# A change to a kernel

A Trainium2 kernel in Tile for eight cores. Each change is traced through the code before it is run; then its result is given, and at the end why.

## The inputs

From the reference program:

~~~python
kernel_name = 'mk_pixart_resid_d1_seqx_r8_bc4d80'
~~~

The reference program's inputs, by name, type and shape, before any split over the cores:

~~~text
x: bfloat16 [16, 128, 128]
ctx_1024: bfloat16 [16, 128, 128]
cond_1024: bfloat16 [16, 128]
L0_xcond_fusion_W: bfloat16 [128, 256]
L0_xcond_fusion_b: bfloat16 [128]
L0_xcond_ln_gamma: bfloat16 [128]
L0_xcond_ln_beta: bfloat16 [128]
L0_ffn_Wq: bfloat16 [128, 128]
L0_ffn_bq: bfloat16 [128]
L0_ffn_Wk: bfloat16 [128, 128]
L0_ffn_bk: bfloat16 [128]
L0_ffn_Wv: bfloat16 [128, 128]
L0_ffn_bv: bfloat16 [128]
L0_ffn_Wo: bfloat16 [128, 128]
L0_ffn_bo: bfloat16 [128]
L0_ffn_router_w: bfloat16 [128, 1]
L0_ffn_router_b: bfloat16 [1]
L0_ffn_W1: bfloat16 [4, 128, 512]
L0_ffn_b1: bfloat16 [4, 512]
L0_ffn_W2: bfloat16 [4, 512, 128]
L0_ffn_b2: bfloat16 [4, 128]
L0_ffn_ln1_g: bfloat16 [128]
L0_ffn_ln1_b: bfloat16 [128]
L0_ffn_ln2_g: bfloat16 [128]
L0_ffn_ln2_b: bfloat16 [128]
~~~

## The kernel

This version passes the check below.

~~~python
import numpy as np
import ml_dtypes
from concourse import mybir
ACT = mybir.ActivationFunctionType
OP = mybir.AluOpType
AX = mybir.AxisListType
BF = mybir.dt.bfloat16
F16 = mybir.dt.float16
F32 = mybir.dt.float32
I32 = mybir.dt.int32
P = 128
EPS = 1e-5
NB = 2
BIG = 1e30
_CORES = ("core_a", "core_b", "hbm")
def input_shard_spec():
    return {"x": (_CORES, None, None)}
R_COND, R_GAM, R_BET, R_FB, R_BV, R_BO, R_RW, R_G1, R_B1, R_B2 = 0, 4, 5, 6, 7, 8, 9, 10, 11, 12
NA, NBV = 6, 7
NV = NA + NBV
def _consts():
    eye = np.eye(P, dtype=np.float32)
    cen = eye - 1.0 / P
    return np.concatenate([eye, cen, -cen], 1).astype(np.float16)
def _consts2():
    t = np.zeros((P, 3 * P), np.float32)
    t[0, 0:P] = 1.0
    for c in range(2):
        t[c, P + c * P:P + (c + 1) * P] = 1.0
    return t.astype(np.float16)
def _masks():
    t = np.zeros((P, 4, P), np.float32)
    for e in range(4):
        t[e, e] = -BIG
    return t.reshape(P, 4 * P).astype(ml_dtypes.bfloat16)
def _chunksel():
    t = np.zeros((P, 4, P), np.float32)
    for c in range(4):
        t[32 + c, c] = 1.0
    return t.reshape(P, 4 * P).astype(ml_dtypes.bfloat16)
def _headmask():
    t = np.zeros((P, 4, P), np.float32)
    for p in range(P):
        t[p, (p % 64) // 16] = 1.0
    return t.reshape(P, 4 * P).astype(ml_dtypes.bfloat16)
def _consts32():
    t = np.zeros((P, 8), np.float32)
    t[:4, 4] = [0, 1, 2, 3]
    return t
HOPS = {"PA": 197, "PD": 197, "DP": 176, "AP": 163, "AD": 152, "DA": 152, "DD": 127, "AA": 127, "AG": 61, "DG": 68,
        "GD": 70, "GA": 70, "GP": 110, "PP": 0, "GG": 60, "PG": 150}
class Sched:
    def __init__(self):
        self.free = {}
        self.events = {}
        self.units = {}
        self.fill = lambda f, st, dur: None
    def start(self, s, eng):
        return max(s[0] + (HOPS.get(s[4] + eng, 110) if s[4] else 0), self.free.get(eng, 0))
    def pick(self, s):
        y = s[1]
        if y[0] == "X":
            return min(((e, d) for e, d in y[1]), key=lambda o: self.start(s, o[0]) + o[1])
        return (y[1], y[2]) if y[0] == "F" else y
    def run(self, gens, starts, prio):
        live = []
        for i, g in enumerate(gens):
            s = [starts[i], None, g, prio[i], None]
            if self.advance(s, None):
                live.append(s)
        while live:
            moved = False
            for s in list(live):
                y = s[1]
                if y[0] == "W" and y[1] in self.events:
                    s[0], s[4] = max(s[0], self.events[y[1]]), None
                    moved = True
                    if not self.advance(s, None):
                        live.remove(s)
            if moved:
                continue
            for s in sorted(live, key=lambda s: s[0] + s[3]):
                if s[1][0] == "Q" and self.units[s[1][1]]:
                    u = min(self.units[s[1][1]])
                    self.units[s[1][1]].remove(u)
                    if u[0] > s[0]:
                        s[0], s[4] = u[0], None
                    moved = True
                    if not self.advance(s, u[1]):
                        live.remove(s)
                    break
            if moved:
                continue
            ready = [s for s in live if s[1][0] not in "WQ"]
            s = min(ready, key=lambda s: self.start(s, self.pick(s)[0]) + s[3])
            eng, dur = self.pick(s)
            st = self.start(s, eng)
            if eng == "P":
                self.fill(self.free.get(eng, 0), st, dur)
            self.free[eng] = st + dur
            if s[1][0] != "F":
                s[0], s[4] = st + dur, eng
            if not self.advance(s, eng):
                live.remove(s)
    def advance(self, s, val):
        try:
            y = s[2].send(val)
            while y[0] in "SR":
                if y[0] == "S":
                    self.events[y[1]] = s[0] + 150
                else:
                    self.units[y[1]].append((s[0] + 150, y[2]))
                y = next(s[2])
            s[1] = y
            return True
        except StopIteration:
            return False
def kernel(tc, ins, outs):
    nc = tc.nc
    out = outs[0]
    V, S, PE, G = nc.vector, nc.scalar, nc.tensor, nc.gpsimd
    ctab = nc.inline_tensor(_consts(), "ctab")
    ctab2 = nc.inline_tensor(_consts2(), "ctab2")
    ctab32 = nc.inline_tensor(_consts32(), "ctab32")
    cmask = nc.inline_tensor(_masks(), "cmask")
    csel = nc.inline_tensor(_chunksel(), "csel")
    hsel = nc.inline_tensor(_headmask(), "hsel")
    with tc.sbuf_pool(name="w", bufs=1) as wp, tc.sbuf_pool(name="t", bufs=2) as tp, tc.psum_pool(name="ps", bufs=1) as pp:
        def bank(i, name):
            return pp.tile([P, 512], F32, name=name, tag=f"k{i}", bufs=1)
        dz = wp.tile([P, 512], F16, name="dz")
        V.memset(dz[:], 0.0)
        warm = [bank(6, "warm0"), 0]
        def dummy(n):
            if warm[0] is not None:
                PE.matmul(warm[0][:, 0:n], lhsT=dz[:, 0:P], rhs=dz[:, 0:n], start=True, stop=True)
        pe_busy = []
        def fill(f, st, dur):
            if st > 2300:
                w0 = st - 3400
                have = sum(min(e, st) - max(s, w0) for s, e in pe_busy if e > w0)
                for _ in range(max(0, min(int((1900 - have) / 62), int((st - f) * 0.65 / 62)))):
                    dummy(P)
                    pe_busy.append((f, f + 62))
                    f += 62
            pe_busy.append((st, st + dur))
        x_t = wp.tile([P, NB, P], BF, name="x_t")
        nc.sync.dma_start(out=x_t[:], in_=ins["x"].rearrange("b s h -> s b h"))
        cc = wp.tile([P, 3 * P], F16, name="cc")
        nc.scalar.dma_start(out=cc[:], in_=ctab[:])
        ident, cen, cneg = (cc[:, i * P:(i + 1) * P] for i in range(3))
        wctx = wp.tile([P, 4, P], BF, name="wctx")
        nc.sync.dma_start(out=wctx[:], in_=ins["ctx_1024"][0:4].rearrange("l h i -> h l i"))
        vA = wp.tile([NA, P], BF, name="vA")
        vB = wp.tile([NBV, P], BF, name="vB")
        def vload(eng, nm, t, r):
            src = ins[nm]
            src = src[:].unsqueeze(0) if len(src.shape) == 1 else src[:, :].rearrange("a b -> b a")
            eng.dma_start(out=t[r:r + 1, :], in_=src)
        nc.sync.dma_start(out=vA[0:4, :], in_=ins["cond_1024"][0:4, :])
        vload(nc.scalar, "L0_xcond_ln_gamma", vA, R_GAM)
        vload(nc.scalar, "L0_xcond_ln_beta", vA, R_BET)
        S.preload_act_table_set("sigmoid_and_others")
        for i, nm in enumerate(("L0_xcond_fusion_b", "L0_ffn_bv", "L0_ffn_bo", "L0_ffn_router_w", "L0_ffn_ln1_g", "L0_ffn_ln1_b", "L0_ffn_ln2_b")):
            if i >= 4:
                vload(nc.sync, nm, vB, i)
        cc2 = wp.tile([P, 3 * P], F16, name="cc2")
        nc.sync.dma_start(out=cc2[:], in_=ctab2[:])
        onesr, sel2 = cc2[:, 0:P], cc2[:, P:3 * P]
        fw = wp.tile([P, 2, P], BF, name="fw")
        nc.sync.dma_start(out=fw[:], in_=ins["L0_xcond_fusion_W"].rearrange("h (d i) -> h d i", d=2))
        wqkvo = wp.tile([P, 4, P], BF, name="wqkvo")
        for i, nm in ((3, "L0_ffn_Wo"), (0, "L0_ffn_Wq"), (1, "L0_ffn_Wk"), (2, "L0_ffn_Wv")):
            nc.sync.dma_start(out=wqkvo[:, i, :], in_=ins[nm][:, :])
        c32 = wp.tile([P, 8], F32, name="c32")
        nc.sync.dma_start(out=c32[:], in_=ctab32[:])
        qkb = wp.tile([P, 2, 8, 16], BF, name="qkb")
        V.memset(qkb[:], 0.0)
        V.memset(qkb[0:2, 1, :, 8:9], 1.0)
        nc.sync.dma_start(out=qkb[0:2, 0, :, 0:8], in_=ins["L0_ffn_bq"].rearrange("(g h d) -> g h d", g=2, h=8))
        nc.sync.dma_start(out=qkb[0:2, 1, :, 0:8], in_=ins["L0_ffn_bk"].rearrange("(g h d) -> g h d", g=2, h=8))
        hm = wp.tile([P, 4, P], BF, name="hm")
        nc.sync.dma_start(out=hm[:].rearrange("p h k -> p (h k)"), in_=hsel[:])
        rb = wp.tile([4, 1], BF, name="rb")
        nc.sync.dma_start(out=rb[:], in_=ins["L0_ffn_router_b"][:].unsqueeze(0).broadcast_to([4, 1]))
        b1m = wp.tile([P, 4, P], BF, name="b1m")
        nc.sync.dma_start(out=b1m[:].rearrange("p e f -> p (e f)"), in_=cmask[:])
        nc.sync.dma_start(out=b1m[32:36, :, :], in_=ins["L0_ffn_b1"].rearrange("e (c f) -> c e f", c=4))
        nmr = []
        for b in range(NB):
            t = wp.tile([P, 4, P], BF, name=f"nmr{b}")
            nc.sync.dma_start(out=t[:].rearrange("p e f -> p (e f)"), in_=csel[:])
            nmr.append(t)
        b2r = wp.tile([P, P], BF, name="b2r")
        G.memset(b2r[:], 0.0)
        nc.sync.dma_start(out=b2r[0:4, :], in_=ins["L0_ffn_b2"][:, :])
        g2b = wp.tile([P, P], BF, name="g2b")
        nc.sync.dma_start(out=g2b[:], in_=ins["L0_ffn_ln2_g"][:].unsqueeze(0).broadcast_to([P, P]))
        w1 = wp.tile([P, 4, 512], BF, name="w1")
        nc.sync.dma_start(out=w1[:], in_=ins["L0_ffn_W1"].rearrange("e i f -> i e f"))
        w2 = wp.tile([P, 4, 4, P], BF, name="w2")
        nc.sync.dma_start(out=w2[:], in_=ins["L0_ffn_W2"].rearrange("e (c f) h -> f e c h", c=4))
        mhalf = wp.tile([P, 2], F32, name="mhalf")
        G.memset(mhalf[:], -0.5)
        epsc = wp.tile([P, 1], F32, name="epsc")
        G.memset(epsc[:], EPS)
        rows = wp.tile([P, 3, P], F16, name="rows")
        G.memset(rows[:], 0.0)
        wpad = wp.tile([P, 2, 16, 16], BF, name="wpad")
        G.memset(wpad[:], 0.0)
        rb32 = wp.tile([4, 1], F32, name="rb32")
        nmx, va, mks = [], [], []
        for b in range(NB):
            mks.append(wp.tile([P, P], BF, name=f"mk{b}"))
            G.memset(mks[b][:], 0.0)
            nmx.append(wp.tile([P, 2, 8, 16], BF, name=f"nmx{b}"))
            G.memset(nmx[b][:], 0.0)
            va.append(wp.tile([P, 16, 9], BF, name=f"va{b}"))
            G.memset(va[b][:, :, 8:9], 1.0)
        msched = tc.manual_schedule(engines={mybir.EngineType.PE, mybir.EngineType.Activation, mybir.EngineType.DVE, mybir.EngineType.Pool})
        msched.__enter__()
        for _ in range(7):
            dummy(512)
        mvs = wp.tile([P, NB, 2], F32, name="mvs")
        vex = wp.tile([P, NB], F32, name="vex")
        rsx = wp.tile([P, NB], F32, name="rsx")
        xT = wp.tile([P, NB, P], F16, name="xT")
        xhT = wp.tile([P, NB, P], F16, name="xhT")
        wT = wp.tile([P, 4, P], BF, name="wT")
        vc = wp.tile([P, NV], F32, name="vc")
        vcb = wp.tile([P, NV], BF, name="vcb")
        nub = wp.tile([P, 4], F32, name="nub")
        gam = vc[:, R_GAM:R_GAM + 1]
        betb = vcb[:, R_BET:R_BET + 1]
        wg = wp.tile([P, 3, P], F16, name="wg")
        cg = wp.tile([P, P], F16, name="cg")
        ub = wp.tile([P, 4], F32, name="ub")
        cbr = wp.tile([P, P], F16, name="cbr")
        V.memset(cbr[:], 0.0)
        pw = bank(7, "pw")
        def xln(b):
            st = tp.tile([P, 6], F32, name=f"stx{b}")
            yield "D", 202
            V.bn_stats(out=st[:], in_=x_t[:, b, :])
            yield "D", 75
            V.bn_aggr(out=mvs[:, b, :], in_=st[:])
            yield "D", 69
            V.tensor_scalar(out=vex[:, b:b + 1], in0=mvs[:, b, 1:2], scalar1=EPS, scalar2=None, op0=OP.add)
            yield "G", 505
            G.tensor_tensor(out=rsx[:, b:b + 1], in0=vex[:, b:b + 1], in1=mhalf[:, 0:1], op=OP.pow)
            yield "S", f"xpow{b}"
            xh = tp.tile([P, P], F16, name=f"xh{b}")
            yield "D", 223
            V.tensor_scalar(out=xh[:], in0=x_t[:, b, :], scalar1=mvs[:, b, 0:1], scalar2=rsx[:, b:b + 1], op0=OP.subtract, op1=OP.mult)
            pt = bank(2 * b, f"pt{b}")
            yield "P", 110
            PE.matmul(pt[:, 0:P], lhsT=xh[:], rhs=ident, start=True, stop=True)
            yield "D", 198
            V.tensor_copy(out=xhT[:, b, :], in_=pt[:, 0:P])
            yield from layer0(b)
            yield "S", f"gates{b}"
        def prep_w0():
            yield "P", 440
            for l in range(4):
                PE.matmul(pw[:, l * P:(l + 1) * P], lhsT=wctx[:, l, :], rhs=ident, start=True, stop=True)
            yield "A", 158
            S.copy(out=wT[:, 0, :], in_=pw[:, 0:P])
            pv = bank(5, "pv")
            yield "P", 30
            PE.matmul(pv[:, 0:NA], lhsT=vA[:], rhs=ident[0:NA, 0:NA], start=True, stop=True)
            yield "D", 75
            V.tensor_copy(out=vc[:, 0:NA], in_=pv[:, 0:NA])
            yield "D", 69
            V.tensor_scalar(out=nub[:, 0:1], in0=vc[:, 0:1], scalar1=-1.0, scalar2=None, op0=OP.mult)
            yield "D", 69
            V.tensor_copy(out=vcb[:, 0:NA], in_=vc[:, 0:NA])
            yield from prep_gru()
        def prep_dma():
            yield "W", "xpow1"
            for i, nm in enumerate(("L0_xcond_fusion_b", "L0_ffn_bv", "L0_ffn_bo", "L0_ffn_router_w")):
                yield "G", 510
                vload(nc.gpsimd, nm, vB, i)
        def prep_vb():
            yield "W", "vb"
            yield "P", 30
            pv = bank(7, "pv2")
            PE.matmul(pv[:, 0:NBV], lhsT=vB[:], rhs=ident[0:NBV, 0:NBV], start=True, stop=True)
            yield "D", 75
            V.tensor_copy(out=vc[:, NA:NV], in_=pv[:, 0:NBV])
            yield "D", 69
            V.tensor_copy(out=vcb[:, NA:NV], in_=vc[:, NA:NV])
        def prep_gru():
            yield "A", 300
            S.copy(out=wT[:, 1:4, :], in_=pw[:, P:4 * P].rearrange("p (l h) -> p l h", l=3))
            yield "D", 160
            V.tensor_scalar(out=cg[:], in0=cen, scalar1=gam, scalar2=None, op0=OP.mult)
            yield "D", 230
            V.tensor_scalar(out=wg[:], in0=wT[:, 1:4, :], scalar1=gam, scalar2=None, op0=OP.mult)
            pb = bank(7, "pb")
            yield "P", 120
            for l in range(1, 4):
                PE.matmul(pb[:, l:l + 1], lhsT=wT[:, l, :], rhs=betb, start=True, stop=True)
            PE.matmul(pb[0:1, P:2 * P], lhsT=betb, rhs=cen, start=True, stop=True)
            yield "D", 70
            V.tensor_tensor(out=ub[:, 1:4], in0=pb[:, 1:4], in1=vc[:, 1:4], op=OP.add)
            yield "D", 70
            V.tensor_scalar(out=nub[:, 1:4], in0=ub[:, 1:4], scalar1=-1.0, scalar2=None, op0=OP.mult)
            yield "D", 200
            V.tensor_copy(out=cbr[0:1, :], in_=pb[0:1, P:2 * P])
            yield "S", "wgru"
        bankB = {}
        hcrF = {}
        def gates(b, d, l, pu, i):
            a = tp.tile([P, P], F32, name=f"a{b}{d}", tag=f"a{b}{d}")
            ac = tp.tile([P, P], F32, name=f"ac{b}{d}", tag=f"ac{b}{d}")
            th = tp.tile([P, P], F32, name=f"th{b}{d}", tag=f"th{b}{d}")
            nb_ = tp.tile([P, P], F32, name=f"nb{b}{d}", tag=f"nb{b}{d}")
            yield "A", 251
            S.activation(out=a[:], in_=pu, func=ACT.Sigmoid, bias=nub[:, l:l + 1], scale=-1.0)
            yield "F", "D", 135
            V.tensor_scalar(out=ac[:], in0=a[:], scalar1=1e-8, scalar2=None, op0=OP.max)
            yield "A", 251
            S.activation(out=th[:], in_=pu, func=ACT.Tanh, bias=ub[:, l:l + 1] if l else vc[:, 0:1], scale=1.0)
            yield "R", "u", i
            yield "D", 202
            V.scalar_tensor_tensor(out=nb_[:], in0=a[:], scalar=1.0, in1=th[:], op0=OP.subtract, op1=OP.mult)
            return ac, nb_
        def after(b, d, l, ac, nb_, hprev):
            g = 2 * b + d
            h = tp.tile([P, P], F16, name=f"h{b}{d}", tag=f"h{b}{d}")
            rv = slice(None, None, -1) if d else slice(None)
            pB = bankB[g]
            ft, tk = pB[:, 2 * P:3 * P], pB[:, 0:P]
            if l > 0:
                yield "F", "P", 264
                PE.matmul(ft, lhsT=cg[:], rhs=hprev[:], start=True, stop=False)
                PE.matmul(ft, lhsT=cbr[:], rhs=onesr, start=False, stop=False)
                PE.matmul(tk, lhsT=hprev[:], rhs=cg[:], start=False, stop=False)
                PE.matmul(tk, lhsT=onesr, rhs=cbr[:], start=False, stop=False)
            yield "D", 316
            V.tensor_tensor_scan(out=h[:, rv], data0=ac[:, rv], data1=nb_[:, rv], initial=0.0, op0=OP.mult, op1=OP.add)
            yield "P", 132
            PE.matmul(ft, lhsT=cneg, rhs=h[:], start=(l == 0), stop=False)
            PE.matmul(tk, lhsT=h[:], rhs=cneg, start=False, stop=True)
            jk = tp.tile([P, P + 1], BF, name=f"jk{b}{d}", tag=f"jk{b}{d}")
            ve = tp.tile([P, 1], F32, name=f"ve{b}{d}", tag=f"ve{b}{d}")
            r = tp.tile([P, 1], F16, name=f"r{b}{d}", tag=f"r{b}{d}")
            hs = tp.tile([P, P], F32, name=f"hs{b}{d}", tag=f"hs{b}{d}")
            yield "A", 251
            S.activation(out=jk[:], in_=pB[:, 0:P + 1], func=ACT.Square, scale=P ** -0.5, accum_out=ve[:])
            yield "F", "A", 158
            S.copy(out=hs[:], in_=ft)
            yield "G", 505
            G.tensor_tensor(out=r[:], in0=ve[:], in1=mhalf[:, 0:1], op=OP.pow)
            i = yield "Q", "u"
            yield "P", 66
            pu = bank(i, f"pr{b}{d}{l}")
            PE.matmul(pu[:, 0:P], lhsT=r[:, 0:1].broadcast_to([P, P]), rhs=ident, start=True, stop=True)
            hn = tp.tile([P, P], F16, name=f"hcr{b}{d}", tag=f"hcr{b}{d}")
            yield "D", 202
            V.tensor_tensor(out=hn[:], in0=pu[:, 0:P], in1=hs[:], op=OP.mult)
            if l == 3:
                yield "R", "u", i
                return hn
            if l == 0:
                yield "W", "wgru"
            yield "P", 66
            PE.matmul(pu[:, P:2 * P], lhsT=wg[:, l, :], rhs=hn[:], start=True, stop=True)
            return hn, pu[:, P:2 * P], i
        shared0 = {}
        def layer0(b):
            i = yield "Q", "u"
            yield "P", 66
            pu = bank(i, f"pu0{b}")
            PE.matmul(pu[:, 0:P], lhsT=wT[:, 0, :], rhs=xhT[:, b, :], start=True, stop=True)
            shared0[b] = yield from gates(b, 0, 0, pu[:, 0:P], i)
        def stream(b, d):
            g = 2 * b + d
            yield "W", f"gates{b}"
            if g not in bankB:
                bankB[g] = bank(g, f"pB{g}")
                V.memset(bankB[g][:, P:P + 1], float(np.sqrt(P * EPS)))
            hn, pu, i = yield from after(b, d, 0, *shared0[b], None)
            for l in range(1, 4):
                ac, nb_ = yield from gates(b, d, l, pu, i)
                if l == 3:
                    yield "S", f"tanh{g}"
                    hn = yield from after(b, d, l, ac, nb_, hn)
                else:
                    hn, pu, i = yield from after(b, d, l, ac, nb_, hn)
            hcrF[g] = hn
            yield "S", f"h{g}"
        fT = wp.tile([P, 2, P], BF, name="fT")
        fgt = wp.tile([P, 2, P], F16, name="fgt")
        fgc = wp.tile([P, 2, P], F16, name="fgc")
        fcol = wp.tile([P, 1], F16, name="fcol")
        woT = wp.tile([P, P], BF, name="woT")
        woc = wp.tile([P, P], F16, name="woc")
        def prep_late():
            pf = bank(7, "pf")
            yield "P", 352
            for d in range(2):
                PE.matmul(pf[:, d * P:(d + 1) * P], lhsT=fw[:, d, :], rhs=ident, start=True, stop=True)
                PE.matmul(pf[:, (2 + d) * P:(3 + d) * P], lhsT=fw[:, d, :], rhs=cen, start=True, stop=True)
            yield "A", 264
            S.copy(out=fT[:], in_=pf[:, 0:2 * P].rearrange("p (d h) -> p d h", d=2))
            yield "A", 358
            S.activation(out=fgc[:], in_=pf[:, 2 * P:4 * P].rearrange("p (d h) -> p d h", d=2), func=ACT.Copy, scale=gam)
            yield "D", 200
            V.tensor_scalar(out=fgt[:], in0=fT[:], scalar1=gam, scalar2=None, op0=OP.mult)
            pf2 = bank(7, "pf2")
            yield "P", 110
            PE.matmul(pf2[:, 0:P], lhsT=wqkvo[:, 3, :], rhs=ident, start=True, stop=True)
            for d in range(2):
                PE.matmul(pf2[:, P:P + 1], lhsT=fT[:, d, :], rhs=betb, start=(d == 0), stop=(d == 1))
            yield "D", 70
            V.tensor_tensor(out=fcol[:], in0=pf2[:, P:P + 1], in1=vc[:, R_FB:R_FB + 1], op=OP.add)
            yield "A", 158
            S.copy(out=woT[:], in_=pf2[:, 0:P])
            pr = bank(7, "pr")
            yield "P", 66
            PE.matmul(pr[:, 0:P], lhsT=woT[:], rhs=cen, start=True, stop=True)
            yield "A", 158
            S.copy(out=woc[:], in_=pr[:, 0:P])
            yield "P", 385
            PE.matmul(pr[0:1, P:2 * P], lhsT=fcol[:], rhs=cen, start=True, stop=True)
            PE.matmul(pr[0:1, 2 * P:3 * P], lhsT=fcol[:], rhs=ident, start=True, stop=False)
            PE.matmul(pr[0:1, 2 * P:3 * P], lhsT=vcb[:, R_B2:R_B2 + 1], rhs=ident, start=False, stop=True)
            PE.matmul(pr[0:1, 3 * P:4 * P], lhsT=vcb[:, R_BO:R_BO + 1], rhs=cen, start=True, stop=False)
            PE.matmul(pr[0:1, 3 * P:4 * P], lhsT=vcb[:, R_BV:R_BV + 1], rhs=woc[:], start=False, stop=True)
            yield "A", 400
            S.copy(out=rows[0:1].rearrange("p c h -> p (c h)"), in_=pr[0:1, P:4 * P])
            yield "S", "late"
        def prep_pool():
            for i in range(2):
                yield "G", 230
                G.tensor_copy(out=wpad[:, i, :, 0:8], in_=wqkvo[:, i, :].rearrange("p (h d) -> p h d", d=8))
            yield "W", "late"
            yield "G", 124
            G.tensor_copy(out=rb32[:], in_=rb[:])
        def xtrans(b):
            pt = bank(7, f"ptx{b}")
            yield "P", 66
            PE.matmul(pt[:, 0:P], lhsT=x_t[:, b, :], rhs=ident, start=True, stop=True)
            yield "A", 158
            S.copy(out=xT[:, b, :], in_=pt[:, 0:P])
        def chain(*gens):
            for g in gens:
                yield from g
        def exp_table():
            for g in range(4):
                yield "W", f"tanh{g}"
            yield "A", 1283
            S.preload_act_table_set("natural_log_exp_and_others")
            yield "S", "table"
        qps, kps, kms, qp2s, srcTs, x1bs, pos, p1s, x3s, hTs, pk2s = ({} for _ in range(11))
        ys = [wp.tile([P, P], BF, name=f"y{b}") for b in range(NB)]
        every = [wp.tile([P, 8, P], BF, name=f"every{b}") for b in range(NB)]
        sc = 8 ** -0.5
        def rsq(b, nm, var):
            l = tp.tile([P, 1], F32, name=f"l{nm}{b}")
            r = tp.tile([P, 1], F32, name=f"r{nm}{b}")
            yield "A", 188
            S.activation(out=l[:], in_=var, func=ACT.Ln, bias=epsc[:], scale=1.0)
            yield "A", 94
            S.activation(out=r[:], in_=l[:], func=ACT.Exp, scale=-0.5)
            return r
        def fuse(b):
            yield "W", "late"
            yield "W", f"h{2 * b}"
            yield "W", f"h{2 * b + 1}"
            h0, h1 = hcrF[2 * b], hcrF[2 * b + 1]
            p2 = bankB[2 * b]
            yield "P", 264
            PE.matmul(p2[:, 0:P], lhsT=xT[:, b, :], rhs=cen, start=True, stop=False)
            PE.matmul(p2[:, 0:P], lhsT=onesr, rhs=rows[:, 0, :], start=False, stop=False)
            PE.matmul(p2[:, 0:P], lhsT=h0[:], rhs=fgc[:, 0, :], start=False, stop=False)
            PE.matmul(p2[:, 0:P], lhsT=h1[:], rhs=fgc[:, 1, :], start=False, stop=True)
            jk = tp.tile([P, P + 1], BF, name=f"jkf{b}")
            ve = tp.tile([P, 1], F32, name=f"vef{b}")
            rf = tp.tile([P, 1], F32, name=f"rf{b}")
            s16 = tp.tile([P, P], F16, name=f"s16{b}")
            yield "A", 251
            S.activation(out=jk[:], in_=p2[:, 0:P + 1], func=ACT.Square, scale=P ** -0.5, accum_out=ve[:])
            yield "G", 505
            G.tensor_tensor(out=rf[:], in0=ve[:], in1=mhalf[:, 0:1], op=OP.pow)
            yield "D", 258
            V.tensor_scalar(out=s16[:], in0=p2[:, 0:P], scalar1=rf[:], scalar2=None, op0=OP.mult)
            yield "P", 66
            PE.matmul(p2[:, 2 * P:3 * P], lhsT=s16[:], rhs=ident, start=True, stop=True)
            srcT = tp.tile([P, P], F16, name=f"srcT{b}")
            yield "D", 198
            V.tensor_copy(out=srcT[:], in_=p2[:, 2 * P:3 * P])
            srcTs[b] = srcT
            yield "S", f"srcT{b}"
            i = yield "Q", "s"
            yield "P", 270
            pk2 = bank(i, f"pk2{b}")
            project(pk2, 1, srcT)
            kc = tp.tile([P, 2, P], BF, name=f"kc{b}")
            yield "A", 264
            S.copy(out=kc[:].rearrange("p g s -> p (g s)"), in_=pk2[:, 0:2 * P])
            yield "R", "s", i
            for g in range(2):
                km = kms[b, g] = tp.tile([P, 4, P], BF, name=f"km{b}{g}")
                yield "D", 327
                V.tensor_tensor(out=km[:], in0=kc[:, g].unsqueeze(1).broadcast_to([P, 4, P]), in1=hm[:], op=OP.mult)
                yield "S", f"km{b}{g}"
        def project(pj, i, srcT):
            PE.matmul(pj[:, 0:2 * P], lhsT=qkb[:, i].rearrange("p h d -> p (h d)"), rhs=sel2, start=True, stop=False)
            for g in range(2):
                PE.matmul(pj[:, g * P:(g + 1) * P], lhsT=wpad[:, i, 8 * g:8 * g + 8, :].rearrange("p h d -> p (h d)"),
                          rhs=srcT[:], start=False, stop=(g == 1))
        def queries(b):
            yield "W", f"srcT{b}"
            i = yield "Q", "s"
            yield "P", 270
            pq = bank(i, f"pq{b}")
            project(pq, 0, srcTs[b])
            qps[b] = tp.tile([P, 2, P], BF, name=f"qp{b}")
            qp2s[b] = tp.tile([P, 2, P], BF, name=f"qq{b}")
            yield "A", 264
            S.copy(out=qps[b][:].rearrange("p g s -> p (g s)"), in_=pq[:, 0:2 * P])
            yield "S", f"qp{b}"
            yield "R", "s", i
        def values(b):
            yield "W", f"qp{b}"
            h0, h1 = hcrF[2 * b], hcrF[2 * b + 1]
            i = yield "Q", "s"
            yield "P", 330
            p1 = bank(i, f"p1{b}")
            PE.matmul(p1[:, P:2 * P], lhsT=srcTs[b][:], rhs=wqkvo[:, 2, :], start=True, stop=True)
            PE.matmul(p1[:, 0:P], lhsT=xT[:, b, :], rhs=ident, start=True, stop=False)
            PE.matmul(p1[:, 0:P], lhsT=onesr, rhs=rows[:, 1, :], start=False, stop=False)
            PE.matmul(p1[:, 0:P], lhsT=h0[:], rhs=fgt[:, 0, :], start=False, stop=False)
            PE.matmul(p1[:, 0:P], lhsT=h1[:], rhs=fgt[:, 1, :], start=False, stop=True)
            x1bs[b] = tp.tile([P, P], F32, name=f"x1b{b}")
            yield "A", 158
            S.copy(out=va[b][:, :, 0:8], in_=p1[:, P:2 * P].rearrange("p (h d) -> p h d", d=8))
            yield "S", f"va{b}"
            yield "A", 158
            S.copy(out=x1bs[b][:], in_=p1[:, 0:P])
            yield "S", f"x1b{b}"
            yield "R", "s", i
        def attend(b, g):
            yield "W", f"qp{b}"
            yield "W", f"km{b}{g}"
            qp, km, qp2 = qps[b], kms[b, g], qp2s[b]
            ii = []
            for hf in range(2):
                i = yield "Q", "s"
                ii.append(i)
            yield "P", 400
            s1 = [bank(ii[hf], f"s1{b}{g}{hf}") for hf in range(2)]
            for hf in range(2):
                sl = slice(64 * hf, 64 * hf + 64)
                PE.matmul(s1[hf][:], lhsT=qp[sl, g, :], rhs=km[sl, :, :], start=True, stop=True)
            for hf in range(2):
                yield "D", 600
                V.tensor_reduce(out=nmx[b][:, g, 4 * hf:4 * hf + 4, 8], in_=s1[hf][:].rearrange("p (h k) -> p h k", k=P), axis=AX.X, op=OP.max, negate=True)
                yield "R", "s", ii[hf]
            i = yield "Q", "s"
            yield "P", 66
            ptm = bank(i, f"ptm{b}{g}")
            PE.matmul(ptm[:, 0:P], lhsT=nmx[b][:, g].rearrange("p h d -> p (h d)"), rhs=ident, start=True, stop=True)
            yield "D", 202
            V.tensor_tensor(out=qp2[:, g, :], in0=ptm[:, 0:P], in1=qp[:, g, :], op=OP.add)
            yield "R", "s", i
            yield "W", f"va{b}"
            yield "W", "table"
            ii = []
            for hf in range(2):
                i = yield "Q", "s"
                ii.append(i)
            yield "P", 420
            s2 = [bank(ii[hf], f"s2{b}{g}{hf}") for hf in range(2)]
            for h in range(4):
                for hf in range(2):
                    sl = slice(64 * hf, 64 * hf + 64)
                    PE.matmul(s2[hf][:, h * P:(h + 1) * P], lhsT=km[sl, h, :], rhs=qp2[sl, g, :], start=True, stop=True)
            for hf in range(2):
                pr = tp.tile([P, 512], F16, name=f"pr{b}{hf}")
                yield "A", 480
                S.activation(out=pr[:], in_=s2[hf][:], func=ACT.Exp, scale=sc)
                yield "R", "s", ii[hf]
                yield ("F" if hf == 0 else "P"), *(("P", 150) if hf == 0 else (150,))
                if b not in pos:
                    pos[b] = bank(2 * b, f"po{b}")
                    V.memset(pos[b][:, 3 * P:3 * P + 1], float(np.sqrt(P * EPS)))
                po = pos[b]
                for h in range(4):
                    hh = 8 * g + 4 * hf + h
                    PE.matmul(po[:, hh * 9:hh * 9 + 9], lhsT=pr[:, h * P:(h + 1) * P], rhs=va[b][:, hh, :], start=True, stop=True)
            yield "S", f"pv{b}{g}"
        def attn_out(b):
            yield "W", f"pv{b}0"
            yield "W", f"pv{b}1"
            yield "W", f"x1b{b}"
            p3 = pos[b]
            po3 = pos[b][:, 0:144].rearrange("p (h d) -> p h d", d=9)
            ri = tp.tile([P, 16, 1], F32, name=f"ri{b}")
            yield "D", 165
            V.reciprocal(out=ri[:], in_=po3[:, :, 8:9])
            at = tp.tile([P, P], F16, name=f"at{b}")
            yield "D", 202
            V.tensor_tensor(out=at[:].rearrange("p (h d) -> p h d", d=8), in0=po3[:, :, 0:8], in1=ri[:].broadcast_to([P, 16, 8]), op=OP.mult)
            yield "P", 66
            PE.matmul(p3[:, P:2 * P], lhsT=at[:], rhs=ident, start=True, stop=True)
            aT = tp.tile([P, P], F16, name=f"aT{b}")
            eng = yield "X", (("A", 158), ("D", 198))
            (S.copy if eng == "A" else V.tensor_copy)(out=aT[:], in_=p3[:, P:2 * P])
            yield "P", 198
            PE.matmul(p3[:, 2 * P:3 * P], lhsT=srcTs[b][:], rhs=ident, start=True, stop=False)
            PE.matmul(p3[:, 2 * P:3 * P], lhsT=onesr, rhs=rows[:, 2, :], start=False, stop=False)
            PE.matmul(p3[:, 2 * P:3 * P], lhsT=aT[:], rhs=woc[:], start=False, stop=True)
            jk = tp.tile([P, P + 1], BF, name=f"jg{b}")
            ve = tp.tile([P, 1], F32, name=f"vg{b}")
            r = tp.tile([P, 1], F32, name=f"rg{b}")
            yield "A", 251
            S.activation(out=jk[:], in_=p3[:, 2 * P:3 * P + 1], func=ACT.Square, scale=P ** -0.5, accum_out=ve[:])
            yield "G", 505
            G.tensor_tensor(out=r[:], in0=ve[:], in1=mhalf[:, 0:1], op=OP.pow)
            t16 = tp.tile([P, P], F16, name=f"t16{b}")
            yield "D", 258
            V.tensor_scalar(out=t16[:], in0=p3[:, 2 * P:3 * P], scalar1=r[:], scalar2=None, op0=OP.mult)
            yield "P", 66
            PE.matmul(p3[:, P:2 * P], lhsT=t16[:], rhs=ident, start=True, stop=True)
            x3 = tp.tile([P, P], F16, name=f"x3{b}")
            x3s[b] = x3
            yield "D", 319
            V.tensor_scalar(out=x3[:], in0=p3[:, P:2 * P], scalar1=vc[:, R_G1:R_G1 + 1], scalar2=vc[:, R_B1:R_B1 + 1], op0=OP.mult, op1=OP.add)
            yield "P", 66
            PE.matmul(p3[0:4, 0:P], lhsT=vcb[:, R_RW:R_RW + 1].broadcast_to([P, 4]), rhs=x3[:], start=True, stop=True)
            hTs[b] = tp.tile([P, 4, 4, P], BF, name=f"hT{b}")
            yield "S", f"x3{b}"
            pkk = p3[0:4, 0:P]
            ki = tp.tile([4, P], I32, name=f"ki{b}")
            yield "D", 258
            V.tensor_scalar(out=ki[:], in0=pkk, scalar1=rb32[:], scalar2=None, op0=OP.add)
            gt = tp.tile([4, P], F32, name=f"gt{b}")
            yield "D", 263
            V.scalar_tensor_tensor(out=gt[:], in0=pkk, scalar=rb32[:], in1=ki[:], op0=OP.add, op1=OP.is_lt)
            kf = tp.tile([4, P], I32, name=f"kf{b}")
            yield "D", 202
            V.tensor_tensor(out=kf[:], in0=ki[:], in1=gt[:], op=OP.subtract)
            ke = tp.tile([4, P], I32, name=f"ke{b}")
            yield "D", 135
            V.tensor_scalar(out=ke[:], in0=kf[:], scalar1=3, scalar2=None, op0=OP.bitwise_and)
            yield "D", 396
            V.tensor_scalar(out=nmr[b][0:4], in0=ke[:].unsqueeze(1).broadcast_to([4, 4, P]), scalar1=c32[0:4, 4:5], scalar2=None, op0=OP.not_equal)
            yield "S", f"nm{b}"
            yield "G", 257
            G.tensor_scalar(out=mks[b][0:4, :], in0=nmr[b][0:4, 0, :], scalar1=-1.0, scalar2=1.0, op0=OP.mult, op1=OP.add)
            yield "S", f"mk{b}"
        def expert(b, e):
            yield "W", f"x3{b}"
            if e > 0:
                yield "W", f"nm{b}"
            i = yield "Q", "s"
            yield "P", 264
            pe_ = bank(i, f"pe{b}{e}")
            for c in range(4):
                PE.matmul(pe_[:, c * P:(c + 1) * P], lhsT=w1[:, e, c * P:(c + 1) * P], rhs=x3s[b][:], start=(c == 0), stop=False)
            yield "W", f"nm{b}"
            yield "P", 263
            PE.matmul(pe_[:], lhsT=b1m[:, e, :], rhs=nmr[b][:].rearrange("p c s -> p (c s)"), start=False, stop=True)
            o = hTs[b][:, e].rearrange("p c s -> p (c s)")
            eng = yield "X", (("A", 478), ("D", 598))
            if eng == "A":
                S.activation(out=o, in_=pe_[:], func=ACT.Relu)
            else:
                V.tensor_scalar(out=o, in0=pe_[:], scalar1=0.0, scalar2=None, op0=OP.max)
            yield "R", "s", i
            yield "S", f"hT{b}{e}"
        def combine(b):
            yield "W", f"mk{b}"
            yield "P", 132
            pz = pos[b][:, 2 * P:3 * P]
            PE.matmul(pz, lhsT=mks[b][:], rhs=b2r[:], start=True, stop=False)
            PE.matmul(pz, lhsT=x3s[b][:], rhs=ident, start=False, stop=False)
            for e in range(4):
                yield "W", f"hT{b}{e}"
                yield "P", 264
                for c in range(4):
                    PE.matmul(pz, lhsT=hTs[b][:, e, c, :], rhs=w2[:, e, c, :], start=False, stop=(e == 3 and c == 3))
            st = tp.tile([P, 6], F32, name=f"st{b}")
            mv = tp.tile([P, 2], F32, name=f"mv{b}")
            yield "D", 198
            V.bn_stats(out=st[:], in_=pz)
            yield "D", 75
            V.bn_aggr(out=mv[:], in_=st[:])
            z1 = tp.tile([P, P], F32, name=f"z1{b}")
            yield "F", "D", 263
            V.scalar_tensor_tensor(out=z1[:], in0=pz, scalar=mv[:, 0:1], in1=g2b[:], op0=OP.subtract, op1=OP.mult)
            rs = yield from rsq(b, "z", mv[:, 1:2])
            yield "D", 263
            V.scalar_tensor_tensor(out=ys[b][:], in0=z1[:], scalar=rs[:], in1=x1bs[b][:], op0=OP.mult, op1=OP.add)
            yield "G", 1500
            with tc.collective(replica_groups=[list(range(8))], shared_outs=[every[b][:]], sems=1) as c:
                (recv,) = c.sems
                inc = c.remote_dma_broadcast_einops(every[b][:], ys[b][:], remote_sem=recv, repeat="R p f -> S p R f")
                c.wait_inc(recv, inc, acquire=[every[b][:]])
            nc.sync.dma_start(out=out.rearrange("(r b) s h -> b s r h", b=NB)[b], in_=every[b][:])
        sched = Sched()
        sched.fill = fill
        sched.units = {"u": [(0, 4), (0, 5)], "s": []}
        def lend(*events, units=(), us=0, to="s"):
            for e in events:
                yield "W", e
            for _ in range(us):
                i = yield "Q", "u"
                units = units + (i,)
            for i in units:
                yield "R", to, i
        def at(ev):
            yield "S", ev
        gens = [(at("vb"), 6100, 0), (xln(0), 0, 0), (xln(1), 0, 50), (prep_w0(), 1150, -100), (stream(0, 0), 0, 0), (stream(0, 1), 0, 0), (stream(1, 0), 0, 0), (stream(1, 1), 0, 0),
                (chain(xtrans(0), xtrans(1), prep_vb(), prep_late()), 4500, 100), (prep_pool(), 4500, 300), (prep_dma(), 0, 300),
                (lend("late", units=(7,), to="u"), 0, 0), (lend("h1", units=(1,)), 0, 0), (lend("h3", units=(3,)), 0, 0), (lend("h0", "h1", us=1), 0, 0), (lend("h2", "h3", us=2), 0, 0), (exp_table(), 0, 400)]
        for b in range(NB):
            pb = 0
            gens += [(fuse(b), 0, pb), (queries(b), 0, pb), (values(b), 0, pb + 30), (attend(b, 0), 0, pb), (attend(b, 1), 0, pb + 20),
                     (attn_out(b), 0, pb - 200)] + [(expert(b, e), 0, pb + 5 * e) for e in range(4)] + [(combine(b), 0, pb - 100)]
        sched.run(*zip(*gens))
        msched.__exit__(None, None, None)
~~~

## The check

Each version is built for the chip and then run in the instruction-level simulator with its race detector on. The run must end, and the outputs must be finite and agree with the reference within bounds. A version can fail by a data race, a semaphore race, a deadlock, NaN or inf, wrong values, a read of memory that it has not written, or a refusal by the build. The simulator fills memory that was never written with NaN and refuses most reads of bytes that still belong to an earlier tile. Tile gives a tile its slot at its first write; tiles of one tag take their slots in the order in which the code first writes them, while other ready work may be reordered; a deadlock over slots is found when the kernel is built.

## Change 1, to the kernel above

~~~diff
--- before.py
+++ after.py
@@ -721,5 +721,10 @@
             pb = 0
             gens += [(fuse(b), 0, pb), (queries(b), 0, pb), (values(b), 0, pb + 30), (attend(b, 0), 0, pb), (attend(b, 1), 0, pb + 20),
                      (attn_out(b), 0, pb - 200)] + [(expert(b, e), 0, pb + 5 * e) for e in range(4)] + [(combine(b), 0, pb - 100)]
-        sched.run(*zip(*gens))
+        prio = (
+                1500, -233, -38, -103, -2, -10, 12, 70, 117, 127, 387, 1237, 124,
+                -1001, 300, 120, 873, -131, 393, 9, -79, 68, -270, -125, -165, -874,
+                -16, -164, 20, -208, -48, -13, 145, -324, 16, 123, 526, 585, 644,
+        )
+        sched.run([g for g, _, _ in gens], [t for _, t, _ in gens], prio)
         msched.__exit__(None, None, None)
~~~

### Trace

1. Diff, one hunk. `sched.run(*zip(*gens))` becomes `sched.run([g for g, _, _ in gens], [t for _, t, _ in gens], prio)`. Generators and start times stay; the third tuple element gives way to a literal `prio`. No buffer, bank, tag, semaphore or shape is named, but the emission order of all scheduled instructions can change, and with it every order that has no `"W"` event behind it.

2. Does the tuple match in length? `gens` opens with 17 entries (at, 2 xln, prep_w0, 4 stream, chain, prep_pool, prep_dma, 4 lends after `lend("late")` making 5, exp_table), then 11 per batch, so 17 + 22 = 39. `prio` has three rows of 13, which is 39. No index error.

3. Mapping of the early ones: `xln(0)` = -233 (was 0), `xln(1)` = -38 (was 50), `prep_w0` = -103 (was -100), chain = 117, prep_pool = 127, prep_dma = 387. `run` picks the minimum of `self.start(...) + s[3]`, so `xln(0)` gains about 230 against `prep_w0`.

4. Is anything shared between these two without an event? `layer0` reads `wT[:, 0, :]`, and `gates` with l=0 reads `nub[:, 0:1]` and `vc[:, 0:1]`. All are written by `prep_w0`, and neither generator has a `"W"` between. The order comes from the estimates alone, so the loop has to be run by hand.

5. Start of the run. xln0: D 0–202, D 329–404 (DD 127), D 531–600. Their keys -233, 96, 298 beat xln1's 164 and 366. xln0 G 668–1173 (key 435). xln1: D 600–802, D 929–1004. xln0 `xh`: 1173+70 = 1243, key 1010, D 1243–1466, ahead of prep_w0's key 1150-103 = 1047.

6. Middle. prep_w0 P 1150–1590. xln0 `pt` at 1642, key 1409, P to 1752. xln1 `vex` D 1466–1535 (key 1428), G 1603–2108 (key 1565). prep_w0 A at 1590+197 = 1787, key 1684: the copy into `wT[:, 0, :]`, to 1945. xln0 `xhT` copy at 1949, key 1716, to 2147. The `wT` question therefore closes: the copy is emitted before the layer-0 matmul, whose key is 2323-233 = 2090.

7. Next. prep_w0's `pv` matmul: 1945+163 = 2108, key 2005, to 2138. xln0 takes unit 4 at once, since both units carry time 0; its matmul runs 2323–2389 (key 2090). xln1 `xh`: start 2178, key 2140, D to 2401. prep_w0's `V.tensor_copy(out=vc[:, 0:NA]...)`: max(2335, 2401) = 2401, key 2298, to 2476.

8. The deciding pick. prep_w0 next offers `V.tensor_scalar(out=nub[:, 0:1], ...)` at 2476+127 = 2603, key 2500. xln0 offers `S.activation(out=a[:], in_=pu, func=ACT.Sigmoid, bias=nub[:, l:l + 1], scale=-1.0)` at 2389+197 = 2586, key 2353. xln1's P is at 2577, key 2539, and prep_dma's G at 2258, key 2645. The minimum is 2353, so the Sigmoid is emitted first.

9. Does another line write `nub` earlier? `nub` comes from `wp.tile([P, 4], F32, name="nub")` with no memset; its only other write is `nub[:, 1:4]` in `prep_gru`, later still. The Sigmoid thus precedes every writer of `nub` in the traced order. A dependency tracker can then only make the later write wait for this read; it cannot supply the value. With the old numbers, the Sigmoid's key was about 2586 against roughly 2437 to 2500 for `nub`, which kept the right order.

10. Remaining places. Tanh's bias `vc[:, 0:1]` is written at key 2298, before it, so it is sound. `prep_vb` waits on `vb`, which holds time 6250, and reads rows 0–3 of `vB`, which `prep_dma` loads on G with only timing between; its first load is ready at 2258, and whether all four precede 6250+117 depends on Pool traffic not worked out here. The fault found comes earlier in any case.

11. Weighing: the fault at step 8 is fixed by deterministic Python, so it holds on every run. The bias operand is memory with no prior write, and a refusal of that read should come before any NaN reaches an output. A build refusal for a tile read before its first write is the lesser possibility, and NaN the next. The forecast is a read of memory that was never written.

Verdict before the run: it reads memory that it has not written, or goes out of bounds (chance of passing: 4 in 100).

### Result

The version read memory that it had not written, or went out of bounds.

~~~text
concourse.bass_interp.WorkerFailure: Worker process crashed during simulation: 1 (exit code 1), 2 (exit code 1), 3 (exit code 1), 4 (exit code 1), 5 (exit code 1), 6 (exit code 1), 7 (exit code 1), 8 (exit code 1)
Worker 1 raised RuntimeError: Attempt to read data for sbuf tensor nub_195 (id: 45) accessed memory that's uninitialized
(The other workers' errors are in this exception's `raised`, and on stderr.)
~~~

## Trying a fix

Step 8 found this fault. The `nub_195` in the message is the tile of `nub`, which the layer-0 Sigmoid reads as bias before `prep_w0` writes it. A repair needs an event between the two. The same timing-only link, from `prep_dma` to `prep_vb` (step 10), gets one too.

~~~diff
--- before.py
+++ after.py
@@ -273,4 +273,5 @@
             yield "D", 69
             V.tensor_scalar(out=nub[:, 0:1], in0=vc[:, 0:1], scalar1=-1.0, scalar2=None, op0=OP.mult)
+            yield "S", "nub0"
             yield "D", 69
             V.tensor_copy(out=vcb[:, 0:NA], in_=vc[:, 0:NA])
@@ -281,6 +282,8 @@
                 yield "G", 510
                 vload(nc.gpsimd, nm, vB, i)
+            yield "S", "vbrows"
         def prep_vb():
             yield "W", "vb"
+            yield "W", "vbrows"
             yield "P", 30
             pv = bank(7, "pv2")
@@ -374,4 +377,5 @@
             pu = bank(i, f"pu0{b}")
             PE.matmul(pu[:, 0:P], lhsT=wT[:, 0, :], rhs=xhT[:, b, :], start=True, stop=True)
+            yield "W", "nub0"
             shared0[b] = yield from gates(b, 0, 0, pu[:, 0:P], i)
         def stream(b, d):
~~~

The Sigmoid can now be emitted only after `nub[:, 0:1]` and, with it, `vc[:, 0:1]` are written. `prep_w0` takes no unit, so holding unit 4 across the wait cannot block it. The new risk is the shifted order: bank 7 passes from `pb` to `ptx0` while `cbr` still reads `pb`. By the estimates no vector work before that copy needs later matmuls. A fault further on under the new priorities remains possible. Chance of passing: 84 in 100.

The patched version passed the check.

The pass confirms that the two events leave no uninitialized read; no single run tested the `vbrows` pair alone, and no chip ran the patched version. The `nub0` event cures the fault and keeps every priority of the change. The estimated start of the Sigmoid moves from 2586 to 2822, and no lawful overlap is lost, since the estimates end the write of its bias only at 2672. The try says that a repair needs an event; that is too strict, because priorities that put the write first, as in the passing kernel, also keep the order, but only by the estimates. `wT[:, 0, :]`, `wpad`, `rb32` and the columns `gam` and `betb` that `prep_late` reads still reach their readers in other generators by timing alone, so they could take events too.

## Why change 1 failed

The deciding rule, from the code and the build's way of tracking, is that emission order defines which write a read depends on. In the passing kernel only the estimates protected these lines: priorities 0 and -100 gave 2683 for the read against 2437 for the write.

A chip would be harmed too: the Trainium skill's ScalarE page gives `out = func(scale * in + bias)`, and stale bytes would enter batch 0's layer 0, which both its streams use. No such run was made.

The trace in hindsight. Step 8 decided it, and its keys, 2353 for the read and 2500 for the write, recount correctly.

Step 9 is false where it says "the Sigmoid's key was about 2586" under the old numbers. There the layer-0 matmul runs 2420–2486, so the Sigmoid's key is 2683; the write's key is 2437. The order it concluded still holds.

The doubt of step 10, `prep_vb` reading `vB` rows loaded by `prep_dma`, rested on Pool traffic not worked out. The result does not settle it for the failing version; in the patched version the event `vbrows` fixes that order. The list of remaining places in step 10 also leaves out `wpad` and `rb32`, which `prep_pool` writes and other generators read with no event behind the write. The patched version leaves both to timing, and its run passed.

To carry over. When a change alters the priorities, start times or durations of a host-side list scheduler, look for every tile shared by two generators without an event that is set after the write and awaited before the read, and compute whether the write is still picked before the read.
